# A change to a kernel

A Trainium2 kernel in raw Bass. Each change is traced through the code before it is run; then its result is given, and at the end why.

## The inputs

The reference program's inputs, by name, type and shape:

~~~text
x: float32 [50000, 64]
src: int32 [50000]
dst: int32 [50000]
edge_attr_32: float32 [50000, 32]
edge_weight: float32 [50000]
L1_gnn_eps: float32 [1]
L1_gnn_self_W0: float32 [64, 128]
L1_gnn_self_b0: float32 [128]
L1_gnn_self_g0: float32 [128]
L1_gnn_self_beta0: float32 [128]
L1_gnn_self_W1: float32 [128, 64]
L1_gnn_self_b1: float32 [64]
L1_gnn_self_g1: float32 [64]
L1_gnn_self_beta1: float32 [64]
L1_gnn_msg_W0: float32 [96, 128]
L1_gnn_msg_b0: float32 [128]
L1_gnn_msg_g0: float32 [128]
L1_gnn_msg_beta0: float32 [128]
L1_gnn_msg_W1: float32 [128, 64]
L1_gnn_msg_b1: float32 [64]
L1_gnn_msg_g1: float32 [64]
L1_gnn_msg_beta1: float32 [64]
L1_gnn_node_W0: float32 [64, 128]
L1_gnn_node_b0: float32 [128]
L1_gnn_node_g0: float32 [128]
L1_gnn_node_beta0: float32 [128]
L1_gnn_node_W1: float32 [128, 64]
L1_gnn_node_b1: float32 [64]
L1_gnn_node_g1: float32 [64]
L1_gnn_node_beta1: float32 [64]
~~~

## The kernel

This version passes the check below. Parts that the changes do not touch are left out, as marked.

~~~python
import numpy as np
import concourse.bass as bass
from concourse import mybir
from contextlib import ExitStack
N = 50000
E = 50000
D = 64
DE = 32
H = 128
P = 128
T = 392
NP = P * T
FULL = N // T
REST = N - FULL * T
PAD_ID = NP - 1
U = 28
CH = 7
CHUNKS = U // CH
GROUPS = T // U
PAIRS = GROUPS // 2
ZROW = NP
TRASH = NP
K_STEPS = 10
ALPHA = 0.1
XD = D + 1
BIG = 1 << 22
Q = 4
ROUNDS = T // Q
NROUNDS = ROUNDS // 2
TAILS = REST // (2 * Q)
assert REST % (2 * Q) == 0
LEAD_M, LEAD_N = 6, 5
NS = 3
EPS_MLP = 1e-6
EPS_OUT = 1e-5
MLPS = ("msg", "self", "node")
def build_program(nc, A, out):
    fp32, i32 = mybir.dt.float32, mybir.dt.int32
    ALU, ACT, AX = mybir.AluOpType, mybir.ActivationFunctionType, mybir.AxisListType
    OFF = bass.IndirectOffsetOnAxis
    ds = bass.ds
    def dram(name, shape, dt=fp32):
        return nc.dram_tensor(name, shape, dt).ap()
# ... lines 44 to 56 left out
    def grid(table):
        return table.rearrange("(p t) d -> p t d", t=T)
    def line(table):
        return table.rearrange("(p t) -> p t", t=T)
# ... lines 61 to 66 left out
    with ctx:
        ctx.enter_context(nc.allow_non_contiguous_dma(reason="a column of indices beside the rows, and the partitions' next ids"))
        def sb(name, shape, dt=fp32):
            return ctx.enter_context(nc.sbuf_tensor(name, shape, dt))
        def pb(name, shape, dt=fp32):
            return ctx.enter_context(nc.psum_tensor(name, shape, dt))
        def sem(name):
            return ctx.enter_context(nc.semaphore(name))
# ... lines 75 to 85 left out
        src_slot = [sb(f"src_slot{b}", [P, U]) for b in range(2)]
        before = sb("before", [P, U])
# ... lines 88 to 100 left out
        WG_STEPS = 17
        ident = sb("ident", [P, P])
# ... lines 103 to 105 left out
        center = sb("center", [P, P])
        ones = sb("ones", [P, P])
        mean_h = sb("mean_h", [P, 1])
        eps_mlp = sb("eps_mlp", [P, 1])
# ... lines 110 to 120 left out
        KIN = {"msg": D + DE, "self": D, "node": D}
        w0 = {m: sb(f"w0_{m}", [KIN[m], H]) for m in MLPS}
        w1 = {m: sb(f"w1_{m}", [H, D]) for m in MLPS}
        wc = {m: sb(f"wc_{m}", [H, D]) for m in MLPS}
        cols = {m: sb(f"cols_{m}", [H, 3]) for m in MLPS}
        b1 = {m: sb(f"b1_{m}", [1, D]) for m in MLPS}
        c0 = {m: sb(f"c0_{m}", [P, D]) for m in MLPS}
# ... lines 128 to 131 left out
        used = [0]
        def carve(*shape):
            size = int(np.prod(shape))
            a = arena[:, used[0]:used[0] + size]
            used[0] += size
            if len(shape) == 2:
                a = a.rearrange("p (a b) -> p a b", b=shape[1])
            return a
# ... lines 140 to 142 left out
        ht = [carve(Q * P) for _ in range(NS)]
        sq = [carve(Q * P) for _ in range(NS)]
        u = [[carve(Q, D) for _ in range(NS)] for _ in range(2)]
        usq = [[carve(Q, D) for _ in range(NS)] for _ in range(2)]
        sd1, rs1, mn, v2, sd2, rs2 = ([carve(Q) for _ in range(NS)] for _ in range(6))
        msg = [carve(Q, D) for _ in range(2)]
        msg_dst = carve(Q, D)
        msum = [carve(Q, D) for _ in range(2)]
# ... lines 151 to 160 left out
        m_val = [sb(f"m_val{b}", [P, Q]) for b in range(2)]
        e_idx = [[sb(f"e_idx{b}{s}", [P, Q], i32) for s in range(2)] for b in range(2)]
        ps = [pb(f"ps{i}", [P, 512]) for i in range(8)]
        ps_a, ps_b = ps[0:NS], ps[NS:2 * NS]
        ps_eq, ps_sum = ps[6], ps[7]
        names = """const_pads const_zeros const_all prep ids_ready zrow_ready graph_ready in_loaded weights_loaded
            weights_mm weights_ready xa_ready copied ids_written lp_slots_ready eq_before_ps before_done before_kept
            add_rows_written nodes_loaded node_rows_written scaled0 scaled scanned carry_ps carry_ready carry_added
            c_step c_act t_done xt_ready h_done ht_ready c_done sq_ready q_done sd_ready rs_ready scaled_u u_ready
            relu_ready mean_sum centred usq_ready var_ready sd2_ready rs2_ready normed gained out_ready
            eq_ps eq_ready dsum_ps dsum_ready adds_done e_added e_ready e_res f_sum f_cen f_sq f_var f_sd
            f_rs f_out src_slot_ready pool_passed pe_passed sp_passed out_freed""".split()
        (const_pads, const_zeros, const_all, prep, ids_ready, zrow_ready, graph_ready, in_loaded, weights_loaded,
         weights_mm, weights_ready, xa_ready, copied, ids_written, lp_slots_ready, eq_before_ps, before_done, before_kept,
         add_rows_written, nodes_loaded, node_rows_written, scaled0, scaled, scanned, carry_ps, carry_ready,
         carry_added, c_step, c_act, t_done, xt_ready, h_done, ht_ready, c_done, sq_ready, q_done, sd_ready,
         rs_ready, scaled_u, u_ready, relu_ready, mean_sum, centred, usq_ready, var_ready, sd2_ready,
         rs2_ready, normed, gained, out_ready, eq_ps, eq_ready, dsum_ps, dsum_ready, adds_done, e_added, e_ready,
         e_res, f_sum, f_cen, f_sq, f_var, f_sd, f_rs, f_out, src_slot_ready, pool_passed, pe_passed, sp_passed, out_freed) = [sem(n) for n in names]
# ... lines 180 to 189 left out
        def per_step(eng, body):
            with eng.Fori(0, (K_STEPS - 2) // 2) as pair:
                body(2 * pair + 1, 0, 1)
                body(2 * pair + 2, 1, 0)
            body(K_STEPS - 1, 0, 1)
        LAST = 1
        C_OPS = 7
        def rounds(eng, total, lead, tail, body):
            for r in range(lead):
                body(r, r % 2)
            with eng.Fori(0, (total - lead) // 2) as k:
                for b in range(2):
                    body(2 * k + lead + b, (lead + b) % 2)
            for r in range(total, total + tail):
                body(r, r % 2)
        def live(x, total):
            return not isinstance(x, int) or 0 <= x < total
        def later(x, by):
            return not isinstance(x, int) or x >= by
        MSG = (0, ("msg", "msg", "self"), ROUNDS)
        NODE = (NS * ROUNDS, ("node", "node"), NROUNDS)
        def items(net, x):
            before, names, total = net
            if live(x, total):
                for s, m in enumerate(names):
                    yield s, m, before + len(names) * x + s + 1
        def since(net, x, n, d):
            return n - d * len(net[1]) if net[0] or later(x, d) else None
        def wait_old(eng, signal, value):
            if value is not None:
                eng.wait_ge(signal, value)
        M_TAIL, N_TAIL = 5, 3
        def bc(a, n):
            return a.unsqueeze(2).to_broadcast([P, a.shape[1], n])
        def rows(a, q):
            return a.unsqueeze(1).to_broadcast([P, q, a.shape[1]])
        @block.sync
        def _(sp):
# ... lines 228 to 264 left out
            def fill_idx(s, i, b, source):
                for c in range(CHUNKS):
                    sp.wait_ge(gathered[b][c], 16 * CH * (PAIRS * s + i))
                sp.dma_start(idx[b][:, :], line(source)[:, ds((2 * i + b) * U, U)]).then_inc(idx_loaded[b], 16)
            def store_sums(table, s, i, b):
                for c in range(CHUNKS):
                    sp.wait_ge(scanned, T * s + U * (2 * i + b) + CH * (c + 1))
                    sp.dma_start(run_g[table][:, ds((2 * i + b) * U + c * CH, CH), :],
                                 sums[b][:, c * CH:(c + 1) * CH, :]).then_inc(sums_stored[b][c], 16)
            def pass0_out(i, b):
                store_sums(0, 0, i, b)
                sp.wait_ge(scaled0, 3 * (2 * i + b) + 1)
                sp.sem_inc(sp_passed, 1)
                sp.dma_start(line(in_rows)[:, ds((2 * i + b) * U, U)], idx_out[b][:, :]).then_inc(idx_saved[b], 16)
# ... lines 279 to 299 left out
            def load_x(i, b):
                sp.dma_start(xrow[b], xa_g[:, ds((2 * i + b) * U, U), 0:D]).then_inc(x_loaded[b], 16)
            def store_x1(i, b):
                sp.wait_ge(c_step, C_OPS * (2 * i + b + 1))
                sp.dma_start(x1_g[:, ds((2 * i + b) * U, U), :], sums[b][:, :, :]).then_inc(x1_stored[b], 16)
# ... lines 305 to 321 left out
            def msg_round(r, b):
                if live(r, ROUNDS):
                    if later(r, 2):
                        sp.wait_ge(m_got[b], 16 * Q * (r - b))
                    sp.dma_start(m_src[b][:, :], line(src_ids)[:, ds(r * Q, Q)]).then_inc(m_idx[b], 16)
                    sp.dma_start(m_dst[b][:, :], line(dst_ids)[:, ds(r * Q, Q)]).then_inc(m_idx[b], 16)
                    if later(r, 2):
                        sp.wait_ge(t_done, NS * (r - 1))
                    for t in range(2):
                        sp.dma_start(x_in[b][t][:, :, D:D + DE], ea_g[:, ds(r * Q, Q), :]).then_inc(m_rows[b], 16)
                    sp.dma_start(x_in[b][2], x1_g[:, ds(r * Q, Q), :]).then_inc(m_rows[b], 16)
                y = r - 2
                if live(y, ROUNDS):
                    if later(y, 2):
                        sp.wait_ge(eq_ready, y - 1)
                    sp.dma_start(m_val[b][:, :], line(src_vals)[:, ds(y * Q, Q)]).then_inc(m_val_loaded[b], 16)
                y = r - 4
                if live(y, ROUNDS):
                    if later(y, 2):
                        sp.wait_ge(adds_done, 16 * Q * (y - 1))
                        sp.sem_inc(sp_passed, 1)
                    sp.dma_start(m_add[b][:, :], line(add_rows)[:, ds(y * Q, Q)]).then_inc(m_add_loaded[b], 16)
                    sp.wait_ge(scanned, T * K_STEPS + Q * (y + 1))
                    sp.dma_start(msg_g[:, ds(y * Q, Q), :], msum[b]).then_inc(msum_stored[b], 16)
                    sp.wait_ge(out_ready, NS * (y + 1))
                    sp.dma_start(self_g[:, ds(y * Q, Q), :], hself[b]).then_inc(self_stored[b], 16)
# ... lines 348 to 352 left out
            def node_round(r, b):
                if live(r, NROUNDS):
                    if later(r, 2):
                        sp.wait_ge(e_ready, 2 * (r - 1))
                    for s in range(2):
                        at = (2 * r + s) * Q
                        sp.dma_start(e_idx[b][s][:, :], line(node_rows)[:, ds(at, Q)]).then_inc(e_idx_loaded[b], 16)
                        sp.dma_start(e_self[b][s], self_g[:, ds(at, Q), :]).then_inc(e_loaded[b], 16)
                        sp.dma_start(e_agg[b][s], agg_g[:, ds(at, Q), :]).then_inc(e_loaded[b], 16)
                y = r - 1
                if live(y, NROUNDS):
                    if later(y, 2):
                        sp.wait_ge(e_res, 2 * (y - 1))
                    for s in range(2):
                        sp.dma_start(e_x1[1 - b][s], x1_g[:, ds((2 * y + s) * Q, Q), :]).then_inc(e_x1_loaded[1 - b], 16)
                y = r - 3
                if live(y, NROUNDS):
                    for s in range(2):
                        sp.wait_ge(f_out, 2 * y + s + 1)
                        at = (2 * y + s) * Q
                        for p0, p1 in ((0, 112), (112, FULL)):
                            sp.dma_start(out_g[p0:p1, ds(at, Q), :], e_out[1 - b][s][p0:p1]).then_inc(out_stored[1 - b], 16)
            def node_tail(y, b):
                for s in range(2):
                    sp.dma_start(out[ds(FULL * T + (2 * y + s) * Q, Q), :].rearrange("(o q) d -> o q d", o=1),
                                 e_out[b][s][FULL:FULL + 1]).then_inc(tail_stored[b], 16)
            def free_out(y, b, tails):
                if live(y, NROUNDS):
                    sp.wait_ge(out_stored[b], 32 * (y - b + 2))
                    if tails:
                        sp.wait_ge(tail_stored[b], 16 * (y - b + 2))
                    sp.sem_inc(out_freed, 1)
            def with_tail(r, b):
                node_round(r, b)
                if live(r - 3, TAILS):
                    node_tail(r - 3, 1 - b)
                free_out(r - 4, b, live(r - 4, TAILS))
            def without_tail(r, b):
                node_round(r, b)
                free_out(r - 4, b, False)
# ... lines 393 to 434 left out
            def passed():
                pool.sem_inc(pool_passed, 1)
# ... lines 437 to 446 left out
            def gather_group(table, width, s, i, b):
                pool.wait_ge(idx_loaded[b], 16 * (PAIRS * s + i + 1))
                passed()
                for t in range(U):
                    pool.indirect_dma_start(got[b][:, t, 0:width], None, table,
                                            OFF(ap=idx[b][:, t:t + 1], axis=0)).then_inc(gathered[b][t // CH], 16)
            def end_of_pass(s, table):
                for b in range(2):
                    for c in range(CHUNKS):
                        pool.wait_ge(sums_stored[b][c], 16 * PAIRS * (s + 1))
                pool.wait_ge(carry_ready, s + 1)
                passed()
                pool.indirect_dma_start(table, OFF(ap=fix_row[:, 0:1], axis=0), carry[:, :], None,
                                        compute_op=ALU.add).then_inc(carry_added, 16)
                pool.wait_ge(carry_added, 16 * (s + 1))
                passed()
            def one_pass(table, width, s):
                for b in range(2):
                    gather_group(table, width, s, 0, b)
                with pool.Fori(1, PAIRS) as i:
                    for b in range(2):
                        pool.wait_ge(scanned, T * s + U * (2 * i + b - 1))
                        gather_group(table, width, s, i, b)
# ... lines 470 to 473 left out
            def one_step(s, source, target):
                one_pass(run_sums[source][:, :], D, s)
                end_of_pass(s, run_sums[target][:, :])
# ... lines 477 to 486 left out
            def msg_round(r, b):
                y = r - 5
                if live(r, ROUNDS):
                    pool.wait_ge(m_idx[b], 16 * (r - b + 2))
                    if later(r, 2):
                        pool.wait_ge(t_done, NS * (r - 1))
                    passed()
                for t in range(Q):
                    if live(r, ROUNDS):
                        pool.indirect_dma_start(x_in[b][0][:, t, 0:D], None, x1[:, :],
                                                OFF(ap=m_src[b][:, t:t + 1], axis=0)).then_inc(m_got[b], 16)
                        pool.indirect_dma_start(x_in[b][1][:, t, 0:D], None, x1[:, :],
                                                OFF(ap=m_dst[b][:, t:t + 1], axis=0)).then_inc(m_got[b], 16)
                    if live(y, ROUNDS):
                        pool.wait_ge(dsum_ready, y + 1)
                        pool.wait_ge(m_add_loaded[1 - b], 8 * (y - (1 - b) + 2))
                        if not (isinstance(y, int) and y == 0 and t == 0):
                            pool.wait_ge(adds_done, 16 * (Q * y + t))
                        passed()
                        pool.indirect_dma_start(aggr_src[:, :], OFF(ap=m_add[1 - b][:, t:t + 1], axis=0),
                                                dsum[1 - b][:, t, :], None, compute_op=ALU.add).then_inc(adds_done, 16)
# ... lines 508 to 514 left out
            def node_gathers(r, b):
                pool.wait_ge(e_idx_loaded[b], 16 * (r - b + 2))
                if later(r, 2):
                    pool.wait_ge(e_ready, 2 * (r - 1))
                passed()
                for s in range(2):
                    for t in range(Q):
                        pool.indirect_dma_start(e_got[b][s][:, t, :], None, msg_sums[:, :],
                                                OFF(ap=e_idx[b][s][:, t:t + 1], axis=0)).then_inc(e_gathered[b], 16)
            rounds(pool, NROUNDS, LEAD_N, 0, node_gathers)
        @block.scalar
        def _(act):
# ... lines 527 to 538 left out
            with act.Fori(0, PAIRS) as i:
                for b in range(2):
                    g = 2 * i + b
                    act.wait_ge(x_loaded[b], 16 * (i + 1))
                    nc.scalar.activation(xrow[b], xrow[b], ACT.Copy, scale=1.0 + ALPHA).then_inc(c_act, 1)
                    act.wait_ge(c_step, C_OPS * g + 4)
                    nc.scalar.activation(xrow[b], sums[b][:, :, :], ACT.Square).then_inc(c_act, 1)
                    act.wait_ge(c_step, C_OPS * g + 5)
                    nc.scalar.activation(c_sd[:, :], c_sq[:, :], ACT.Sqrt, bias=eps_out[:, 0:1], scale=1.0 / D).then_inc(c_act, 1)
            def transposed_rows(net, x):
                for s, m, n in items(net, x):
                    act.wait_ge(t_done, n)
                    wait_old(act, h_done, since(net, x, n, 1))
                    nc.scalar.activation(xt[s][0:KIN[m], :], ps_a[s][0:KIN[m], :], ACT.Copy).then_inc(xt_ready, 1)
            def hidden(net, x):
                for s, m, n in items(net, x):
                    act.wait_ge(h_done, n)
                    wait_old(act, q_done, since(net, x, n, 1))
                    nc.scalar.activation(ht[s], ps_b[s][:, :], ACT.Relu, bias=cols[m][:, 0:1]).then_inc(ht_ready, 1)
            def squares(net, x):
                for s, m, n in items(net, x):
                    act.wait_ge(c_done, n)
                    nc.scalar.activation(sq[s], ps_a[s][:, :], ACT.Square).then_inc(sq_ready, 1)
            def hidden_dev(net, x):
                for s, m, n in items(net, x):
                    act.wait_ge(q_done, n)
                    wait_old(act, rs_ready, since(net, x, n, 1))
                    nc.scalar.activation(sd1[s], ps_b[s][:, Q * D:Q * D + Q], ACT.Sqrt, bias=eps_mlp[:, 0:1]).then_inc(sd_ready, 1)
            def relu(net, x, b):
                for s, m, n in items(net, x):
                    act.wait_ge(u_ready, n)
                    nc.scalar.activation(u[b][s], u[b][s], ACT.Relu).then_inc(relu_ready, 1)
            def u_squares(net, x, b):
                for s, m, n in items(net, x):
                    act.wait_ge(centred, n)
                    wait_old(act, var_ready, since(net, x, n, 2))
                    nc.scalar.activation(usq[b][s], u[b][s], ACT.Square).then_inc(usq_ready, 1)
            def u_dev(net, x):
                for s, m, n in items(net, x):
                    act.wait_ge(var_ready, n)
                    wait_old(act, rs2_ready, since(net, x, n, 1))
                    nc.scalar.activation(sd2[s], v2[s], ACT.Sqrt, bias=eps_mlp[:, 0:1], scale=1.0 / D).then_inc(sd2_ready, 1)
            def msg_sum(y, b):
                if live(y, ROUNDS):
                    act.wait_ge(dsum_ps, y + 1)
                    if later(y, 2):
                        act.wait_ge(adds_done, 16 * Q * (y - 1))
                    nc.scalar.activation(dsum[b], ps_sum[:, 0:Q * D].rearrange("p (q d) -> p q d", d=D), ACT.Copy).then_inc(dsum_ready, 1)
            def msg_round(r, b):
                hidden_dev(MSG, r - 1)
                transposed_rows(MSG, r)
                u_dev(MSG, r - 2)
                relu(MSG, r - 1, 1 - b)
                hidden(MSG, r)
                u_squares(MSG, r - 1, 1 - b)
                squares(MSG, r)
                msg_sum(r - 3, 1 - b)
            rounds(act, ROUNDS, LEAD_M, M_TAIL, msg_round)
            def final_squares(y, b):
                if live(y, NROUNDS):
                    for s in range(2):
                        act.wait_ge(f_cen, 2 * y + s + 1)
                        if later(y, 2):
                            act.wait_ge(f_var, 2 * (y - 2) + s + 1)
                        nc.scalar.activation(e_sq[b][s], e_y[b][s], ACT.Square).then_inc(f_sq, 1)
            def final_dev(y):
                if live(y, NROUNDS):
                    for s in range(2):
                        act.wait_ge(f_var, 2 * y + s + 1)
                        if later(y, 1):
                            act.wait_ge(f_rs, 2 * (y - 1) + s + 1)
                        nc.scalar.activation(f_sd_t[s], f_v2[s], ACT.Sqrt, bias=eps_out[:, 0:1], scale=1.0 / D).then_inc(f_sd, 1)
            def node_round(r, b):
                hidden_dev(NODE, r - 1)
                transposed_rows(NODE, r)
                u_dev(NODE, r - 2)
                relu(NODE, r - 1, 1 - b)
                final_dev(r - 3)
                hidden(NODE, r)
                u_squares(NODE, r - 1, 1 - b)
                squares(NODE, r)
                final_squares(r - 2, b)
            rounds(act, NROUNDS, LEAD_N, N_TAIL, node_round)
        @block.vector
        def _(dve):
            V = nc.vector
            chain = [0]
            def link(ins):
                chain[0] += 1
                ins.then_inc(prep, 1)
                dve.wait_ge(prep, chain[0])
            dve.wait_ge(in_loaded, 128)
            dve.wait_ge(const_all, 12)
            link(V.tensor_copy(src_f[:, :], src_t[:, :]))
            link(V.tensor_copy(dst_f[:, :], dst_t[:, :]))
            V.tensor_scalar(head_len[:, :], dst_f[:, 0:1], 0.0, None, ALU.mult).then_inc(ids_ready, 1)
            link(V.tensor_scalar(weight9[:, :], weight[:, :], 1.0 - ALPHA, None, ALU.mult))
            link(V.memset(same[:, :], 0.0))
# ... lines 637 to 649 left out
            def lp_slots(i, b):
                g = 2 * i + b
                V.tensor_scalar(lp_slot[b][:, :], lp_index[:, ds(g * U, U)], 0.0, None, ALU.add).then_inc(lp_slots_ready, 1)
                V.tensor_scalar(row_slot[b][:, :], row_id[:, ds(g * U, U)], 0.0, None, ALU.add).then_inc(lp_slots_ready, 1)
            for b in range(2):
                lp_slots(0, b)
            dve.wait_ge(weights_loaded, 16 * 25)
            for k, m in enumerate(MLPS):
                link(V.tensor_scalar(wc[m][:, :], w1[m][:, :], cols[m][:, 1:2], None, ALU.mult))
            link(V.tensor_scalar(eps1[:, :], eps1[:, :], 1.0, None, ALU.add))
            link(V.tensor_scalar(g1["self"][:, :], g1["self"][:, :], eps1[:, 0:1], None, ALU.mult))
            link(V.tensor_scalar(beta1["self"][:, :], beta1["self"][:, :], eps1[:, 0:1], None, ALU.mult))
            dve.wait_ge(weights_mm, 3)
            for k, m in enumerate(MLPS):
                link(V.tensor_copy(c0[m][:, :], ps[1][:, k * D:(k + 1) * D]))
                link(V.tensor_copy(wc[m][:, :], ps[2][:, k * D:(k + 1) * D]))
            V.tensor_copy(gate_v[:, 1:2], wc["node"][:, 0:1]).then_inc(weights_ready, 1)
            def count_before(i, b):
                g = 2 * i + b
                V.tensor_scalar(src_slot[b][:, :], src_f[:, ds(g * U, U)], 0.0, None, ALU.add).then_inc(src_slot_ready, 1)
                dve.wait_ge(src_slot_ready, g + 1)
                if not (isinstance(i, int) and i == 0 and b == 0):
                    dve.wait_ge(before_kept, g)
                for c in range(U // Q):
                    bank = ps[6 + (b + c) % 2]
                    dve.wait_ge(eq_before_ps, U // Q * g + c + 1)
                    for t in range(Q):
                        k = c * Q + t
                        ins = V.scalar_tensor_tensor(bank[:, t * P:(t + 1) * P], bank[:, t * P:(t + 1) * P],
                                                     src_slot[b][:, k:k + 1], lower[:, :], ALU.is_equal, ALU.mult,
                                                     accum_out=before[:, k:k + 1])
                    ins.then_inc(before_done, 1)
                dve.wait_ge(before_done, U // Q * (g + 1))
                V.tensor_scalar(before_all[:, ds(g * U, U)], before[:, :], 1.0, None, ALU.min).then_inc(before_kept, 1)
# ... lines 684 to 717 left out
            def carries(s):
                dve.wait_ge(carry_ps, s + 1)
                if not (isinstance(s, int) and s == 0):
                    dve.wait_ge(carry_added, 16 * s)
                V.tensor_copy(carry[:, :], ps[0][:, 0:D]).then_inc(carry_ready, 1)
# ... lines 723 to 745 left out
            def first_norm(i, b):
                    at = C_OPS * (2 * i + b)
                    for c in range(CHUNKS):
                        dve.wait_ge(gathered[b][c], 16 * CH * (PAIRS * K_STEPS + i + 1))
                    dve.wait_ge(c_act, 3 * (2 * i + b) + 1)
                    for c in range(CHUNKS):
                        dve.wait_ge(sums_stored[b][c], 16 * PAIRS * K_STEPS)
                    if not (isinstance(i, int) and i == 0):
                        dve.wait_ge(x1_stored[b], 16 * i)
                    V.scalar_tensor_tensor(sums[b][:, :, :], got[b][:, :, 0:D], 1.0 - ALPHA, xrow[b], ALU.mult, ALU.add).then_inc(c_step, 1)
                    dve.wait_ge(c_step, at + 1)
                    V.tensor_reduce(c_mean[:, :], sums[b][:, :, :], AX.X, ALU.add).then_inc(c_step, 1)
                    dve.wait_ge(c_step, at + 2)
                    V.tensor_scalar(c_mean[:, :], c_mean[:, :], 1.0 / D, None, ALU.mult).then_inc(c_step, 1)
                    dve.wait_ge(c_step, at + 3)
                    V.tensor_tensor(sums[b][:, :, :], sums[b][:, :, :], bc(c_mean[:, :], D), ALU.subtract).then_inc(c_step, 1)
                    dve.wait_ge(c_act, 3 * (2 * i + b) + 2)
                    V.tensor_reduce(c_sq[:, :], xrow[b], AX.X, ALU.add).then_inc(c_step, 1)
                    dve.wait_ge(c_act, 3 * (2 * i + b) + 3)
                    V.reciprocal(c_rs[:, :], c_sd[:, :]).then_inc(c_step, 1)
                    dve.wait_ge(c_step, at + 6)
                    V.tensor_tensor(sums[b][:, :, :], sums[b][:, :, :], bc(c_rs[:, :], D), ALU.mult).then_inc(c_step, 1)
            for b in range(2):
                first_norm(0, b)
            with dve.Fori(1, PAIRS) as i:
                for b in range(2):
                    first_norm(i, b)
            def hidden_rs(net, x):
                for s, m, n in items(net, x):
                    dve.wait_ge(sd_ready, n)
                    V.reciprocal(rs1[s], sd1[s]).then_inc(rs_ready, 1)
            def affine(net, x, b):
                for s, m, n in items(net, x):
                    dve.wait_ge(rs_ready, n)
                    wait_old(dve, gained, since(net, x, n, 2))
                    q = ps_b[s][:, 0:Q * D].rearrange("p (q d) -> p q d", d=D)
                    V.tensor_tensor(u[b][s], q, bc(rs1[s], D), ALU.mult).then_inc(scaled_u, 1)
                for s, m, n in items(net, x):
                    dve.wait_ge(scaled_u, n)
                    V.tensor_tensor(u[b][s], u[b][s], rows(c0[m][:, :], Q), ALU.add).then_inc(u_ready, 1)
            def u_sums(net, x, b):
                for s, m, n in items(net, x):
                    dve.wait_ge(relu_ready, n)
                    V.tensor_reduce(mn[s], u[b][s], AX.X, ALU.add).then_inc(mean_sum, 1)
            def u_centre(net, x, b):
                for s, m, n in items(net, x):
                    dve.wait_ge(mean_sum, n)
                    V.scalar_tensor_tensor(u[b][s], bc(mn[s], D), -1.0 / D, u[b][s], ALU.mult, ALU.add).then_inc(centred, 1)
            def u_vars(net, x, b):
                for s, m, n in items(net, x):
                    dve.wait_ge(usq_ready, n)
                    wait_old(dve, sd2_ready, since(net, x, n, 1))
                    V.tensor_reduce(v2[s], usq[b][s], AX.X, ALU.add).then_inc(var_ready, 1)
            def u_rs(net, x):
                for s, m, n in items(net, x):
                    dve.wait_ge(sd2_ready, n)
                    V.reciprocal(rs2[s], sd2[s]).then_inc(rs2_ready, 1)
            def gain(net, x, b, outs, free):
                for s, m, n in items(net, x):
                    dve.wait_ge(rs2_ready, n)
                    free(s)
                    for t in range(Q):
                        ins = V.scalar_tensor_tensor(outs[s][:, t, :], u[b][s][:, t, :], rs2[s][:, t:t + 1], g1[m][:, :],
                                                     ALU.mult, ALU.mult)
                    ins.then_inc(gained, 1)
            def bias(net, x, outs):
                for s, m, n in items(net, x):
                    dve.wait_ge(gained, n)
                    V.tensor_tensor(outs[s], outs[s], rows(beta1[m][:, :], Q), ALU.add).then_inc(out_ready, 1)
# ... lines 815 to 826 left out
            def equal_src(y, b):
                if live(y, ROUNDS):
                    dve.wait_ge(m_val_loaded[b], 8 * (y - b + 2))
                    dve.wait_ge(eq_ps, y + 1)
                    if later(y, 2):
                        dve.wait_ge(dsum_ps, y - 1)
                    V.tensor_tensor(eq[b], ps_eq[:, :].rearrange("p (q n) -> p q n", n=P), bc(m_val[b][:, :], P),
                                    ALU.is_equal).then_inc(eq_ready, 1)
            def msg_round(r, b):
                y = r - 2
                outs = (msg_dst, msg[b], hself[b])
                def free(s):
                    if s == 0 and later(y, 1):
                        dve.wait_ge(scanned, T * K_STEPS + Q * y)
                    if s == 1 and later(y, 2):
                        dve.wait_ge(dsum_ps, y - 1)
                    if s == 2 and later(y, 2):
                        dve.wait_ge(self_stored[b], 8 * (y - b))
                hidden_rs(MSG, r - 1)
                u_vars(MSG, y, b)
                affine(MSG, r - 1, 1 - b)
                u_rs(MSG, y)
                gain(MSG, y, b, outs, free)
                u_sums(MSG, r - 1, 1 - b)
                bias(MSG, y, outs)
                u_centre(MSG, r - 1, 1 - b)
                msg_scan(y, b)
                equal_src(y, b)
            rounds(dve, ROUNDS, LEAD_M, M_TAIL, msg_round)
            carries(K_STEPS)
            def node_inputs(r, b):
                if live(r, NROUNDS):
                    for s in range(2):
                        dve.wait_ge(e_loaded[b], 32 * (r - b + 2))
                        V.tensor_tensor(e_self[b][s], e_self[b][s], e_agg[b][s], ALU.add).then_inc(e_added, 1)
                    for s in range(2):
                        dve.wait_ge(e_added, 2 * r + s + 1)
                        dve.wait_ge(e_gathered[b], 16 * Q * (r - b + 2))
                        if later(r, 2):
                            dve.wait_ge(t_done, NS * ROUNDS + 2 * (r - 2) + s + 1)
                        V.tensor_tensor(e_x[b][s], e_self[b][s], e_got[b][s], ALU.add).then_inc(e_ready, 1)
# ... lines 868 to 879 left out
            def final_vars(y, b):
                if live(y, NROUNDS):
                    for s in range(2):
                        dve.wait_ge(f_sq, 2 * y + s + 1)
                        if later(y, 1):
                            dve.wait_ge(f_sd, 2 * (y - 1) + s + 1)
                        V.tensor_reduce(f_v2[s], e_sq[b][s], AX.X, ALU.add).then_inc(f_var, 1)
            def final_norm(y, b):
                if live(y, NROUNDS):
                    for s in range(2):
                        dve.wait_ge(f_sd, 2 * y + s + 1)
                        V.reciprocal(f_rs_t[s], f_sd_t[s]).then_inc(f_rs, 1)
                    for s in range(2):
                        dve.wait_ge(f_rs, 2 * y + s + 1)
                        if later(y, 2):
                            dve.wait_ge(out_freed, y - 1)
                        V.tensor_tensor(e_out[b][s], e_y[b][s], bc(f_rs_t[s], D), ALU.mult).then_inc(f_out, 1)
            def node_round(r, b):
                hidden_rs(NODE, r - 1)
                final_vars(r - 3, 1 - b)
                node_inputs(r, b)
                u_vars(NODE, r - 2, b)
                affine(NODE, r - 1, 1 - b)
                u_rs(NODE, r - 2)
                gain(NODE, r - 2, b, e_y[b], lambda s: None)
                final_norm(r - 3, 1 - b)
                bias(NODE, r - 2, e_y[b])
                u_sums(NODE, r - 1, 1 - b)
                residual(r - 2, b)
                u_centre(NODE, r - 1, 1 - b)
            rounds(dve, NROUNDS, LEAD_N, N_TAIL, node_round)
        @block.tensor
        def _(pe):
            M = nc.tensor.matmul
            pe.wait_ge(const_all, 12)
            pe.wait_ge(ids_ready, 1)
            M(ps[0][:, 0:P], dst_f[:, 0:1].to_broadcast([P, P]), ident[:, :], start=True, stop=True).then_inc(weights_mm, 1)
            pe.wait_ge(weights_loaded, 16 * 25)
            for k, m in enumerate(MLPS):
                at = ps[1][:, k * D:(k + 1) * D]
                M(at, cols[m][:, 2:3].to_broadcast([P, P]), w1[m][:, :], start=True, stop=False)
                ins = M(at, ones[0:1, :], b1[m][:, :], start=False, stop=True)
            ins.then_inc(weights_mm, 1)
            pe.wait_ge(prep, WG_STEPS)
            for k, m in enumerate(MLPS):
                ins = M(ps[2][:, k * D:(k + 1) * D], center[:, :], wc[m][:, :], start=True, stop=True)
            ins.then_inc(weights_mm, 1)
            def src_rows(i, b):
                g = 2 * i + b
                pe.wait_ge(src_slot_ready, g + 1)
                for c in range(U // Q):
                    bank = ps[6 + (b + c) % 2]
                    if not (isinstance(i, int) and b == 0 and c < 2):
                        pe.wait_ge(before_done, U // Q * g + c - 1)
                    for t in range(Q):
                        k = c * Q + t
                        ins = M(bank[:, t * P:(t + 1) * P], src_slot[b][:, k:k + 1].to_broadcast([P, P]), ident[:, :], start=True, stop=True)
                    ins.then_inc(eq_before_ps, 1)
            for b in range(2):
                src_rows(0, b)
# ... lines 940 to 942 left out
            def carries(s, tail):
                if tail is None:
                    pe.wait_ge(scanned, T * (s + 1))
                    tail = sums[1][:, U - 1, :]
                else:
                    pe.wait_ge(scanned, T * K_STEPS + T)
                if not (isinstance(s, int) and s == 0):
                    pe.wait_ge(carry_ready, s)
                M(ps[0][:, 0:D], carry_sel[:, :], tail, start=True, stop=True).then_inc(carry_ps, 1)
            pe.wait_ge(graph_ready, 1)
            carries(0, None)
# ... lines 954 to 957 left out
            def transposes(net, x, xs, ready):
                for s, m, n in items(net, x):
                    ready(s)
                    wait_old(pe, sq_ready, since(net, x, n, 1))
                    pe.sem_inc(pe_passed, 1)
                    for t in range(Q):
                        ins = nc.tensor.transpose(ps_a[s][0:KIN[m], t * P:(t + 1) * P], xs[s][:, t, :], ident[:, :])
                    ins.then_inc(t_done, 1)
            def hidden(net, x):
                for s, m, n in items(net, x):
                    pe.wait_ge(xt_ready, n)
                    wait_old(pe, scaled_u, since(net, x, n, 1))
                    M(ps_b[s][:, :], w0[m][:, :], xt[s][0:KIN[m], :], start=True, stop=True).then_inc(h_done, 1)
            def centre_hidden(net, x):
                for s, m, n in items(net, x):
                    pe.wait_ge(ht_ready, n)
                    M(ps_a[s][:, :], center[:, :], ht[s], start=True, stop=True).then_inc(c_done, 1)
            def second_layer(net, x):
                for s, m, n in items(net, x):
                    pe.wait_ge(sq_ready, n)
                    for t in range(Q):
                        M(ps_b[s][:, t * D:(t + 1) * D], ht[s][:, t * P:(t + 1) * P], wc[m][:, :], start=True, stop=True)
                    for t in range(Q):
                        ins = M(ps_b[s][:, Q * D + t:Q * D + t + 1], sq[s][:, t * P:(t + 1) * P], mean_h[:, :], start=True, stop=True)
                    ins.then_inc(q_done, 1)
            def src_columns(y, b):
                if live(y, ROUNDS):
                    pe.wait_ge(m_val_loaded[b], 8 * (y - b + 2))
                    if later(y, 1):
                        pe.wait_ge(eq_ready, y)
                    for t in range(Q):
                        ins = M(ps_eq[:, t * P:(t + 1) * P], m_val[b][:, t:t + 1].to_broadcast([P, P]), ident[:, :], start=True, stop=True)
                    ins.then_inc(eq_ps, 1)
            def column_sums(y, b):
                if live(y, ROUNDS):
                    pe.wait_ge(out_ready, NS * y + 2)
                    pe.wait_ge(eq_ready, y + 1)
                    if later(y, 1):
                        pe.wait_ge(dsum_ready, y)
                    for t in range(Q):
                        ins = M(ps_sum[:, t * D:(t + 1) * D], eq[b][:, t, :], msg[b][:, t, :], start=True, stop=True)
                    ins.then_inc(dsum_ps, 1)
            def msg_round(r, b):
                def ready(s):
                    pe.wait_ge(m_got[b], 16 * Q * (r - b + 2))
                    pe.wait_ge(m_rows[b], 24 * (r - b + 2))
                src_columns(r - 2, b)
                transposes(MSG, r, x_in[b], ready)
                hidden(MSG, r)
                column_sums(r - 3, 1 - b)
                centre_hidden(MSG, r)
                second_layer(MSG, r)
            rounds(pe, ROUNDS, LEAD_M, M_TAIL, msg_round)
            carries(K_STEPS, msum[1][:, Q - 1, :])
            pe.wait_ge(carry_ready, K_STEPS + 1)
            def node_round(r, b):
                transposes(NODE, r, e_x[b], lambda s: pe.wait_ge(e_ready, 2 * r + s + 1))
                hidden(NODE, r)
                centre_hidden(NODE, r)
                second_layer(NODE, r)
            rounds(pe, NROUNDS, LEAD_N, N_TAIL, node_round)
def kernel(**inputs):
    from concourse import bacc
    from concourse.bass_utils import run_bass_kernel_spmd
    nc = bacc.Bacc("TRN2", target_bir_lowering=False, num_devices=1)
    arrays, aps = {}, {}
    for name, value in inputs.items():
        a = np.ascontiguousarray(value)
        arrays[f"in_{name}"] = a
        aps[name] = nc.dram_tensor(f"in_{name}", a.shape, mybir.dt.from_np(a.dtype), kind="ExternalInput").ap()
    out = nc.dram_tensor("out_x", (N, D), mybir.dt.float32, kind="ExternalOutput").ap()
    build_program(nc, aps, out)
    result = run_bass_kernel_spmd(nc, [arrays], core_ids=[0])
    return result.results[0]["out_x"]
~~~

## The check

Each version is built for the chip and then run in the instruction-level simulator with its race detector on. The run must end, and the outputs must be finite and agree with the reference within bounds. A version can fail by a data race, a semaphore race, a deadlock, NaN or inf, wrong values, a read of memory that it has not written, or a refusal by the build. The simulator fills memory that was never written with NaN and refuses most reads of bytes that still belong to an earlier tile. The race detector takes semaphore waits and drains, with what follows from them, as order. Queue order serves between TensorE's matmuls and transposes, except in the row-tile case below; on another engine it does not order a compute instruction's write after an earlier compute instruction's read, whatever the distance. It also counts as data races, when nothing orders them, two engines on one PSUM bank and 32-partition quadrant, reads included; two matmuls from different row tiles of one tiling mode into one bank and quadrant; and two Pool instructions in which different Q7 cores both read or both write the same 16 partitions, the cores being counted from each operand's start partition. A wait on an engine's compute instruction covers its earlier compute instructions. Most reads of SBUF or PSUM bytes last written under another tensor's name are refused, padding included.

## Change 1, to the kernel above

~~~diff
--- before.py
+++ after.py
@@ -121,7 +121,7 @@
         KIN = {"msg": D + DE, "self": D, "node": D}
         w0 = {m: sb(f"w0_{m}", [KIN[m], H]) for m in MLPS}
         w1 = {m: sb(f"w1_{m}", [H, D]) for m in MLPS}
-        wc = {m: sb(f"wc_{m}", [H, D]) for m in MLPS}
+        wc = {m: sb(f"wc_{m}", [H, D + 1]) for m in MLPS}
         cols = {m: sb(f"cols_{m}", [H, 3]) for m in MLPS}
         b1 = {m: sb(f"b1_{m}", [1, D]) for m in MLPS}
         c0 = {m: sb(f"c0_{m}", [P, D]) for m in MLPS}
@@ -144,7 +144,7 @@
         sq = [carve(Q * P) for _ in range(NS)]
         u = [[carve(Q, D) for _ in range(NS)] for _ in range(2)]
         usq = [[carve(Q, D) for _ in range(NS)] for _ in range(2)]
-        sd1, rs1, mn, v2, sd2, rs2 = ([carve(Q) for _ in range(NS)] for _ in range(6))
+        msq, v1, v1c, sd1, rs1, mn, v2, sd2, rs2 = ([carve(Q) for _ in range(NS)] for _ in range(9))
         msg = [carve(Q, D) for _ in range(2)]
         msg_dst = carve(Q, D)
         msum = [carve(Q, D) for _ in range(2)]
@@ -162,18 +162,21 @@
         e_idx = [[sb(f"e_idx{b}{s}", [P, Q], i32) for s in range(2)] for b in range(2)]
         ps = [pb(f"ps{i}", [P, 512]) for i in range(8)]
         ps_a, ps_b = ps[0:NS], ps[NS:2 * NS]
+        QW = D + 2
+        def output(s):
+            return ps_b[s][:, 0:Q * QW].rearrange("p (q w) -> p q w", w=QW)
         ps_eq, ps_sum = ps[6], ps[7]
         names = """const_pads const_zeros const_all prep ids_ready zrow_ready graph_ready in_loaded weights_loaded
             weights_mm weights_ready xa_ready copied ids_written lp_slots_ready eq_before_ps before_done before_kept
             add_rows_written nodes_loaded node_rows_written scaled0 scaled scanned carry_ps carry_ready carry_added
-            c_step c_act t_done xt_ready h_done ht_ready c_done sq_ready q_done sd_ready rs_ready scaled_u u_ready
+            c_step c_act t_done xt_ready h_done ht_ready msq_ready v1_ready v1c_ready sq_ready q_done sd_ready rs_ready scaled_u u_ready
             relu_ready mean_sum centred usq_ready var_ready sd2_ready rs2_ready normed gained out_ready
             eq_ps eq_ready dsum_ps dsum_ready adds_done e_added e_ready e_res f_sum f_cen f_sq f_var f_sd
             f_rs f_out src_slot_ready pool_passed pe_passed sp_passed out_freed""".split()
         (const_pads, const_zeros, const_all, prep, ids_ready, zrow_ready, graph_ready, in_loaded, weights_loaded,
          weights_mm, weights_ready, xa_ready, copied, ids_written, lp_slots_ready, eq_before_ps, before_done, before_kept,
          add_rows_written, nodes_loaded, node_rows_written, scaled0, scaled, scanned, carry_ps, carry_ready,
-         carry_added, c_step, c_act, t_done, xt_ready, h_done, ht_ready, c_done, sq_ready, q_done, sd_ready,
+         carry_added, c_step, c_act, t_done, xt_ready, h_done, ht_ready, msq_ready, v1_ready, v1c_ready, sq_ready, q_done, sd_ready,
          rs_ready, scaled_u, u_ready, relu_ready, mean_sum, centred, usq_ready, var_ready, sd2_ready,
          rs2_ready, normed, gained, out_ready, eq_ps, eq_ready, dsum_ps, dsum_ready, adds_done, e_added, e_ready,
          e_res, f_sum, f_cen, f_sq, f_var, f_sd, f_rs, f_out, src_slot_ready, pool_passed, pe_passed, sp_passed, out_freed) = [sem(n) for n in names]
@@ -379,6 +382,7 @@
             def free_out(y, b, tails):
                 if live(y, NROUNDS):
                     sp.wait_ge(out_stored[b], 32 * (y - b + 2))
+                    sp.sem_inc(sp_passed, 1)
                     if tails:
                         sp.wait_ge(tail_stored[b], 16 * (y - b + 2))
                     sp.sem_inc(out_freed, 1)
@@ -557,13 +561,18 @@
                     nc.scalar.activation(ht[s], ps_b[s][:, :], ACT.Relu, bias=cols[m][:, 0:1]).then_inc(ht_ready, 1)
             def squares(net, x):
                 for s, m, n in items(net, x):
-                    act.wait_ge(c_done, n)
-                    nc.scalar.activation(sq[s], ps_a[s][:, :], ACT.Square).then_inc(sq_ready, 1)
+                    act.wait_ge(ht_ready, n)
+                    nc.scalar.activation(sq[s], ht[s], ACT.Square).then_inc(sq_ready, 1)
+            def mean_squares(net, x):
+                for s, m, n in items(net, x):
+                    act.wait_ge(q_done, n)
+                    wait_old(act, v1_ready, since(net, x, n, 1))
+                    nc.scalar.activation(msq[s], output(s)[:, :, D], ACT.Square).then_inc(msq_ready, 1)
             def hidden_dev(net, x):
                 for s, m, n in items(net, x):
-                    act.wait_ge(q_done, n)
+                    act.wait_ge(v1c_ready, n)
                     wait_old(act, rs_ready, since(net, x, n, 1))
-                    nc.scalar.activation(sd1[s], ps_b[s][:, Q * D:Q * D + Q], ACT.Sqrt, bias=eps_mlp[:, 0:1]).then_inc(sd_ready, 1)
+                    nc.scalar.activation(sd1[s], v1c[s], ACT.Sqrt, bias=eps_mlp[:, 0:1]).then_inc(sd_ready, 1)
             def relu(net, x, b):
                 for s, m, n in items(net, x):
                     act.wait_ge(u_ready, n)
@@ -585,13 +594,14 @@
                         act.wait_ge(adds_done, 16 * Q * (y - 1))
                     nc.scalar.activation(dsum[b], ps_sum[:, 0:Q * D].rearrange("p (q d) -> p q d", d=D), ACT.Copy).then_inc(dsum_ready, 1)
             def msg_round(r, b):
+                mean_squares(MSG, r - 1)
+                transposed_rows(MSG, r)
                 hidden_dev(MSG, r - 1)
-                transposed_rows(MSG, r)
                 u_dev(MSG, r - 2)
                 relu(MSG, r - 1, 1 - b)
                 hidden(MSG, r)
+                squares(MSG, r)
                 u_squares(MSG, r - 1, 1 - b)
-                squares(MSG, r)
                 msg_sum(r - 3, 1 - b)
             rounds(act, ROUNDS, LEAD_M, M_TAIL, msg_round)
             def final_squares(y, b):
@@ -609,14 +619,15 @@
                             act.wait_ge(f_rs, 2 * (y - 1) + s + 1)
                         nc.scalar.activation(f_sd_t[s], f_v2[s], ACT.Sqrt, bias=eps_out[:, 0:1], scale=1.0 / D).then_inc(f_sd, 1)
             def node_round(r, b):
+                mean_squares(NODE, r - 1)
+                transposed_rows(NODE, r)
                 hidden_dev(NODE, r - 1)
-                transposed_rows(NODE, r)
                 u_dev(NODE, r - 2)
                 relu(NODE, r - 1, 1 - b)
                 final_dev(r - 3)
                 hidden(NODE, r)
+                squares(NODE, r)
                 u_squares(NODE, r - 1, 1 - b)
-                squares(NODE, r)
                 final_squares(r - 2, b)
             rounds(act, NROUNDS, LEAD_N, N_TAIL, node_round)
         @block.vector
@@ -655,14 +666,15 @@
                 lp_slots(0, b)
             dve.wait_ge(weights_loaded, 16 * 25)
             for k, m in enumerate(MLPS):
-                link(V.tensor_scalar(wc[m][:, :], w1[m][:, :], cols[m][:, 1:2], None, ALU.mult))
+                link(V.tensor_scalar(wc[m][:, 0:D], w1[m][:, :], cols[m][:, 1:2], None, ALU.mult))
             link(V.tensor_scalar(eps1[:, :], eps1[:, :], 1.0, None, ALU.add))
             link(V.tensor_scalar(g1["self"][:, :], g1["self"][:, :], eps1[:, 0:1], None, ALU.mult))
             link(V.tensor_scalar(beta1["self"][:, :], beta1["self"][:, :], eps1[:, 0:1], None, ALU.mult))
             dve.wait_ge(weights_mm, 3)
             for k, m in enumerate(MLPS):
                 link(V.tensor_copy(c0[m][:, :], ps[1][:, k * D:(k + 1) * D]))
-                link(V.tensor_copy(wc[m][:, :], ps[2][:, k * D:(k + 1) * D]))
+                link(V.tensor_copy(wc[m][:, 0:D], ps[2][:, k * D:(k + 1) * D]))
+                link(V.tensor_copy(wc[m][:, D:D + 1], mean_h[:, :]))
             V.tensor_copy(gate_v[:, 1:2], wc["node"][:, 0:1]).then_inc(weights_ready, 1)
             def count_before(i, b):
                 g = 2 * i + b
@@ -770,6 +782,14 @@
             with dve.Fori(1, PAIRS) as i:
                 for b in range(2):
                     first_norm(i, b)
+            def hidden_var(net, x):
+                for s, m, n in items(net, x):
+                    dve.wait_ge(msq_ready, n)
+                    V.scalar_tensor_tensor(v1[s], msq[s], -1.0, output(s)[:, :, D + 1], ALU.mult, ALU.add).then_inc(v1_ready, 1)
+                for s, m, n in items(net, x):
+                    dve.wait_ge(v1_ready, n)
+                    wait_old(dve, sd_ready, since(net, x, n, 1))
+                    V.tensor_scalar(v1c[s], v1[s], 0.0, None, ALU.max).then_inc(v1c_ready, 1)
             def hidden_rs(net, x):
                 for s, m, n in items(net, x):
                     dve.wait_ge(sd_ready, n)
@@ -778,8 +798,7 @@
                 for s, m, n in items(net, x):
                     dve.wait_ge(rs_ready, n)
                     wait_old(dve, gained, since(net, x, n, 2))
-                    q = ps_b[s][:, 0:Q * D].rearrange("p (q d) -> p q d", d=D)
-                    V.tensor_tensor(u[b][s], q, bc(rs1[s], D), ALU.mult).then_inc(scaled_u, 1)
+                    V.tensor_tensor(u[b][s], output(s)[:, :, 0:D], bc(rs1[s], D), ALU.mult).then_inc(scaled_u, 1)
                 for s, m, n in items(net, x):
                     dve.wait_ge(scaled_u, n)
                     V.tensor_tensor(u[b][s], u[b][s], rows(c0[m][:, :], Q), ALU.add).then_inc(u_ready, 1)
@@ -842,8 +861,9 @@
                         dve.wait_ge(dsum_ps, y - 1)
                     if s == 2 and later(y, 2):
                         dve.wait_ge(self_stored[b], 8 * (y - b))
+                hidden_var(MSG, r - 1)
+                u_vars(MSG, y, b)
                 hidden_rs(MSG, r - 1)
-                u_vars(MSG, y, b)
                 affine(MSG, r - 1, 1 - b)
                 u_rs(MSG, y)
                 gain(MSG, y, b, outs, free)
@@ -895,8 +915,9 @@
                             dve.wait_ge(out_freed, y - 1)
                         V.tensor_tensor(e_out[b][s], e_y[b][s], bc(f_rs_t[s], D), ALU.mult).then_inc(f_out, 1)
             def node_round(r, b):
+                hidden_var(NODE, r - 1)
+                final_vars(r - 3, 1 - b)
                 hidden_rs(NODE, r - 1)
-                final_vars(r - 3, 1 - b)
                 node_inputs(r, b)
                 u_vars(NODE, r - 2, b)
                 affine(NODE, r - 1, 1 - b)
@@ -922,7 +943,7 @@
             ins.then_inc(weights_mm, 1)
             pe.wait_ge(prep, WG_STEPS)
             for k, m in enumerate(MLPS):
-                ins = M(ps[2][:, k * D:(k + 1) * D], center[:, :], wc[m][:, :], start=True, stop=True)
+                ins = M(ps[2][:, k * D:(k + 1) * D], center[:, :], wc[m][:, 0:D], start=True, stop=True)
             ins.then_inc(weights_mm, 1)
             def src_rows(i, b):
                 g = 2 * i + b
@@ -933,7 +954,7 @@
                         pe.wait_ge(before_done, U // Q * g + c - 1)
                     for t in range(Q):
                         k = c * Q + t
-                        ins = M(bank[:, t * P:(t + 1) * P], src_slot[b][:, k:k + 1].to_broadcast([P, P]), ident[:, :], start=True, stop=True)
+                        ins = nc.tensor.transpose(bank[:, t * P:(t + 1) * P], src_slot[b][:, k:k + 1].to_broadcast([P, P]), ident[:, :])
                     ins.then_inc(eq_before_ps, 1)
             for b in range(2):
                 src_rows(0, b)
@@ -958,7 +979,7 @@
             def transposes(net, x, xs, ready):
                 for s, m, n in items(net, x):
                     ready(s)
-                    wait_old(pe, sq_ready, since(net, x, n, 1))
+                    wait_old(pe, xt_ready, since(net, x, n, 1))
                     pe.sem_inc(pe_passed, 1)
                     for t in range(Q):
                         ins = nc.tensor.transpose(ps_a[s][0:KIN[m], t * P:(t + 1) * P], xs[s][:, t, :], ident[:, :])
@@ -968,17 +989,15 @@
                     pe.wait_ge(xt_ready, n)
                     wait_old(pe, scaled_u, since(net, x, n, 1))
                     M(ps_b[s][:, :], w0[m][:, :], xt[s][0:KIN[m], :], start=True, stop=True).then_inc(h_done, 1)
-            def centre_hidden(net, x):
+            def second_layer(net, x):
                 for s, m, n in items(net, x):
                     pe.wait_ge(ht_ready, n)
-                    M(ps_a[s][:, :], center[:, :], ht[s], start=True, stop=True).then_inc(c_done, 1)
-            def second_layer(net, x):
+                    for t in range(Q):
+                        M(output(s)[:, t, 0:D + 1], ht[s][:, t * P:(t + 1) * P], wc[m][:, :], start=True, stop=True)
                 for s, m, n in items(net, x):
                     pe.wait_ge(sq_ready, n)
                     for t in range(Q):
-                        M(ps_b[s][:, t * D:(t + 1) * D], ht[s][:, t * P:(t + 1) * P], wc[m][:, :], start=True, stop=True)
-                    for t in range(Q):
-                        ins = M(ps_b[s][:, Q * D + t:Q * D + t + 1], sq[s][:, t * P:(t + 1) * P], mean_h[:, :], start=True, stop=True)
+                        ins = M(output(s)[:, t, D + 1:D + 2], sq[s][:, t * P:(t + 1) * P], mean_h[:, :], start=True, stop=True)
                     ins.then_inc(q_done, 1)
             def src_columns(y, b):
                 if live(y, ROUNDS):
@@ -986,7 +1005,7 @@
                     if later(y, 1):
                         pe.wait_ge(eq_ready, y)
                     for t in range(Q):
-                        ins = M(ps_eq[:, t * P:(t + 1) * P], m_val[b][:, t:t + 1].to_broadcast([P, P]), ident[:, :], start=True, stop=True)
+                        ins = nc.tensor.transpose(ps_eq[:, t * P:(t + 1) * P], m_val[b][:, t:t + 1].to_broadcast([P, P]), ident[:, :])
                     ins.then_inc(eq_ps, 1)
             def column_sums(y, b):
                 if live(y, ROUNDS):
@@ -1005,7 +1024,6 @@
                 transposes(MSG, r, x_in[b], ready)
                 hidden(MSG, r)
                 column_sums(r - 3, 1 - b)
-                centre_hidden(MSG, r)
                 second_layer(MSG, r)
             rounds(pe, ROUNDS, LEAD_M, M_TAIL, msg_round)
             carries(K_STEPS, msum[1][:, Q - 1, :])
@@ -1013,7 +1031,6 @@
             def node_round(r, b):
                 transposes(NODE, r, e_x[b], lambda s: pe.wait_ge(e_ready, 2 * r + s + 1))
                 hidden(NODE, r)
-                centre_hidden(NODE, r)
                 second_layer(NODE, r)
             rounds(pe, NROUNDS, LEAD_N, N_TAIL, node_round)
 def kernel(**inputs):
~~~

### Trace

1. The hunks in order.
 - `wc` becomes [H, 65].
 - `msq`, `v1`, `v1c` are carved from the arena: 9 tiles of Q floats more (144 bytes a partition).
 - `output(s)` views `ps_b[s]` as 4 blocks of 66 columns.
 - `c_done` gives way to `msq_ready`, `v1_ready`, `v1c_ready`, in both lists at the same place.
 - `free_out` adds one `sp_passed` increment.
 - ScalarE: `squares` reads `ht`; `mean_squares` is new; `hidden_dev` reads `v1c`. Both rounds now run `mean_squares(r-1)`, `transposed_rows(r)`, `hidden_dev(r-1)`, and `squares` moves ahead of `u_squares`.
 - VectorE: writes of `wc` are narrowed and column D gets `mean_h`; `hidden_var` is new; `affine` reads `output(s)`. In both rounds `hidden_var` leads and `hidden_rs` follows `u_vars` (MSG) or `final_vars` (NODE).
 - TensorE: `wc[m][:, 0:D]` in preparation; three-operand transposes replace two broadcast matmuls; `transposes` waits on `xt_ready`; `centre_hidden` goes; `second_layer` is split.

2. Preparation. Do the extra links upset `WG_STEPS = 17`? The new `link(V.tensor_copy(wc[m][:, D:D + 1], mean_h[:, :]))` comes after `dve.wait_ge(weights_mm, 3)`, and that third increment follows TensorE's `pe.wait_ge(prep, WG_STEPS)`. The first seventeen links are therefore the same ones. All 65 columns of `wc` are written before `weights_ready`. `mean_h` is filled in omitted lines; VectorE has passed `const_all` 12 by then. The arena's size is also omitted; growth is small.

3. Arithmetic. Column D of `ht.T @ wc` is the mean of h if `mean_h` holds 1/H, its role in the old variance product; column D+1 is the mean of h squared. `v1 = -msq + E[h^2]`, clamped at 0, is the variance. Four blocks take 264 of 512 fp32 columns, so one bank holds them. Every matmul has `start=True` with disjoint columns, and none accumulates, so cleared written-bits (the Trainium skill's PSUM page) cost nothing.

4. The transposes of a broadcast column. `out = in.T @ identity` gives the same rows as the matmul it replaces, with fp32 in and fp32 in PSUM. A zero free step on the data already stood on the matmul's stationary operand. No following matmul accumulates onto those banks.

5. `ps_b[s]`. Can ScalarE and VectorE meet in this bank? `mean_squares` reads it after `q_done` n; `hidden_var` waits `msq_ready` n before its own read, which is its only PSUM input. `affine` follows on VectorE, and TensorE's next `hidden` waits `scaled_u` of the previous item, which carries all three reads. That chain orders them.

6. `ht`, `sq` and `ps_a`. `hidden` on ScalarE overwrites `ht` after `q_done` of the previous item; that increment came after TensorE's wait on `sq_ready`, so the ScalarE square's read is covered too. `squares` then waits `ht_ready`. `ps_a` is now read by `transposed_rows` alone, which `xt_ready` covers. `carries(K_STEPS)` writes `ps[0]` after `hidden` on TensorE took `xt_ready`, which is enough.

7. Small tiles. `msq` is rewritten after `v1_ready` n-1; `v1c` after `sd_ready` n-1; `v1` after `hidden_rs` took `sd_ready` of the earlier item, which followed `v1c_ready`. `sd1` is held by `rs_ready`. These close.

8. Order of the MSG rounds. ScalarE's round r now waits `t_done`(r) before `hidden_dev(r-1)`. Does `t_done`(r) need anything that follows `hidden_dev(r-1)`? TensorE's `transposes(r)` needs `xt_ready`(r-1), `m_got` and `m_rows` for r, and `src_columns(r-2)` before it needs `eq_ready` r-2, given by VectorE's round r-1. The gathers need `t_done`(r-1), and the interleaved adds need `dsum_ready` r-4, from ScalarE's round r-2. Nothing in round r of VectorE is required, so `hidden_var(r-1)`, then `v1c_ready`, then `hidden_dev(r-1)` can proceed. Trips r = 0 and 1 have the same shape, with fewer waits. The drain rounds past ROUNDS have no `transposed_rows` at all.

9. Order of the NODE rounds, where the transposed input comes from VectorE. `ready` is `pe.wait_ge(e_ready, 2 * r + s + 1)`, and `e_ready` is incremented by the last line of `node_inputs`. VectorE's round is `hidden_var(r-1)`, `final_vars(r-3)`, `hidden_rs(r-1)`, `node_inputs(r)`. Does `hidden_rs(r-1)` depend on `node_inputs(r)`?
 With ROUNDS = 98, NODE starts at 294; items of x = 0 are 295, 296 and of x = 1 are 297, 298.
 - r = 0: the r-1 bodies yield nothing, because `live(-1, total)` is false. `node_inputs(0)` brings `e_ready` to 2, both transposes run, `t_done` reaches 296, and layers follow to `q_done` 296.
 - r = 1, ScalarE: `mean_squares(0)` gives `msq_ready` 296. `transposed_rows(1)` waits `t_done` >= 297.
 - r = 1, TensorE: `transposes(1)`, s = 0, waits `e_ready` >= 3.
 - r = 1, VectorE: `hidden_var(0)` gives `v1c_ready` 296, `final_vars(-2)` is empty, and `hidden_rs(0)` waits `sd_ready` >= 295. `node_inputs(1)` stands behind it.
 - `sd_ready` 295 comes from `hidden_dev(0)`, which stands on ScalarE behind `transposed_rows(1)`.

10. Could something break the ring? The only printed increment of `e_ready` is in `node_inputs`, and `rounds(dve, NROUNDS, LEAD_N, N_TAIL, node_round)` calls it once a round, with no earlier priming. `residual`, partly omitted, would be called with x = -1 at this point only after the blocked line. `t_done` is incremented only by `transposes`. Each engine's own waits stand in program order, so ScalarE cannot reach `hidden_dev(0)` first. Before the change `hidden_dev(r-1)` preceded `transposed_rows(r)`, so `sd_ready` never depended on `t_done`(r). The ring ScalarE -> TensorE -> VectorE -> ScalarE is closed on every schedule.

11. Remaining place: the additional `sp_passed` increment sits after `out_stored`; no reader of it is printed. It cannot raise `sd_ready`, `t_done` or `e_ready`.

12. Weighing. Storage, bank use and arithmetic hold in the printed lines, and the MSG phase is expected to run through. In the node phase, round 1, the three engines are forecast to stand still: `t_done` 297, `e_ready` 3 and `sd_ready` 295 each wait for the next. That is certain on every schedule, so a deadlock is the forecast.

Verdict before the run: it deadlocks (chance of passing: 3 in 100).

### Result

The version deadlocked.

~~~text
DeadlockException: Deadlock detected!
simulate(): machine quiescent with 9 timeline(s) still parked — deadlock:
  Core 0: ACT waits for PE, PE waits for DVE, DVE waits for ACT.
  The program has branches, so an instruction said to be still to come may never run.
  Core 0: ACT is stuck at I-5157 (EventSemaphore, just before kernel.py:556): t_done (Sem129) is 296 and must be >= 297. PE I-11598 (Matmult, kernel.py:985) would add 1, but comes 4 instructions after I-11594, where PE is stuck; 11 more instructions would add to it.
  Core 0: PE is stuck at I-11594 (EventSemaphore, just before kernel.py:985): e_ready (Sem158) is 2 and must be >= 3. DVE I-9907 (TensorTensor, kernel.py:887) would add 1, but comes 5 instructions after I-9898, where DVE is stuck; 11 more instructions would add to it.
  Core 0: DVE is stuck at I-9898 (Reciprocal, kernel.py:796): sd_ready (Sem138) is 294 and must be >= 295. ACT I-5164 (Activation, kernel.py:575) would add 1, but comes 5 instructions after I-5157, where ACT is stuck; 13 more instructions would add to it.
  Core 0: PL is stuck at I-4321 (EventSemaphore, just before kernel.py:526): e_idx_loaded1 (Sem197) is 32 and must be >= 64. SP I-1082 (DMACopy, kernel.py:362) would add 16, but SP is stuck at it; 7 more instructions would add to it.
  Core 0: SP is stuck at I-1082 (DMACopy, kernel.py:362): e_ready (Sem158) 
~~~

## Trying a fix

Steps 9 and 10 found this ring: ScalarE at `t_done` 296 of 297, TensorE at `e_ready` 2 of 3, VectorE at `sd_ready` 294 of 295. A repair must free `e_ready` from `sd_ready`; swapping two VectorE calls does so and keeps ScalarE's new order.

~~~diff
--- before.py
+++ after.py
@@ -918,6 +918,6 @@
                 hidden_var(NODE, r - 1)
                 final_vars(r - 3, 1 - b)
+                node_inputs(r, b)
                 hidden_rs(NODE, r - 1)
-                node_inputs(r, b)
                 u_vars(NODE, r - 2, b)
                 affine(NODE, r - 1, 1 - b)
~~~

`node_inputs(r)` now needs only loads, gathers and `t_done` of round r-2, so `e_ready`, `t_done`, `hidden_dev(r-1)` and `hidden_rs(r-1)` follow in turn. `hidden_var(r-1)` stays ahead and supplies `v1c_ready`. No count or tile size moves. `affine` still follows `hidden_rs`. The remaining risk is a fault later in the node phase that the stall hid, such as the added `sp_passed` increment or an omitted line; a pass is likely. Chance of passing: 91 in 100.

The patched version passed the check.

The run confirms that the swap ends the stall and that nothing it hid fails the check; the patched version was not run on a chip. The patch cures the fault. `hidden_rs(r-1)` now stands behind the loads and gathers of round r. "needs only loads, gathers and `t_done` of round r-2" is not exact: `node_inputs` also waits for VectorE's own `e_added`. "A repair must free `e_ready` from `sd_ready`" is false, because the ring can be cut at another edge: by the printed waits, ScalarE's `hidden_dev` ahead of `transposed_rows` in NODE would free `sd_ready` from `t_done` of round r (not run).

## Why change 1 failed

The deciding rule comes from the code: each engine stops at its own wait, and each missing increment lies behind another's. Before the change `hidden_dev` preceded `transposed_rows` on ScalarE, so `hidden_rs` could stand ahead of `node_inputs` without harm. The Trainium skill's page on debugging hangs names an unsatisfiable set of semaphore waits as a cause, so a chip would hang too (not run).

The trace in hindsight. The forecast was right. Step 9 decided it by running r = 0 and r = 1 with real counts, and step 10 closed the ring by finding the only printed `e_ready` increment. No conclusion fails, but three details do: step 6 calls `transposed_rows` the only reader of `ps_a`, while VectorE's `carries` also reads `ps[0]`, which TensorE's wait on `carry_ready` covers before the node phase; step 7 writes n-1 where `since` gives n-3 in MSG and n-2 in NODE, and step 8 says the gathers need `t_done`(r-1) where their `NS * (r - 1)` is met by the transposes of round r-2. Step 2 rested on left-out lines for the seventeen links and the filling of `mean_h`. The failing run got past the message phase, which bears out step 8. The patched version's pass settles the rest under the check: storage, the shared banks and the variance arithmetic.

To carry over. When a stage is moved behind a wait on one engine, follow that wait through the other engines in each phase separately: here the message phase loads its rows by DMA, but the node phase's rows come from VectorE, whose order closed the ring.
